# A change to a kernel

A Trainium2 kernel in raw Bass. Each change is traced through the code before it is run; then its result is given, and at the end why.

## The inputs

From the reference program:

~~~python
kernel_name = 'mk_seq_postln_d1_jaxref_r8_6f9bcb'
~~~

The reference program's inputs, by name, type and shape:

~~~text
L0_attn_x: float32 [4, 512, 256]
L0_attn_A_log: float32 [256, 16]
L0_attn_D: float32 [256]
L0_attn_W_x: float32 [96, 256]
L0_attn_W_dt: float32 [256, 64]
L0_attn_b_dt: float32 [256]
L0_ffn_router_w: float32 [256, 8]
L0_ffn_w1: float32 [8, 256, 1024]
L0_ffn_w2: float32 [8, 512, 256]
L0_ffn_w_gate: float32 [256, 1024]
L0_ffn_w_up: float32 [256, 1024]
L0_ffn_w_down: float32 [1024, 256]
~~~

## The kernel

This version passes the check below. Parts that the changes do not touch are left out, as marked.

~~~python
from contextlib import ExitStack
import numpy as np
import concourse.bass as bass
from concourse import mybir
P = 128
NB = 4
L = 512
T = NB * L
D = 256
DT = D // P
NS = 16
GC = P // NS
NG = D // GC
NQ = NG // 4
R = 64
XR = R + 2 * NS
TT = L // P
E = 8
INTER = 512
SI = 1024
NI = SI // P
NBLK = (2 * T) // P + E - 1
REGION = T + P
NLIST = E * REGION + P
ROW = D + 2
TRASH = T
EPS = 1e-5
# ... lines 28 to 31 left out
ACT = mybir.ActivationFunctionType
ALU = mybir.AluOpType
AX = mybir.AxisListType.X
ds = bass.ds
PREP = ["dp", "z0", "z1", "B", "C"]
FIRST_QUAD = ["x0", "x1", "x2", "x3"]
RING = 3
TURN = ["turn0", "turn1"]
GATES = [f"{w}{i}" for i in range(NI) for w in "gu"]
BANK = {"down0": 0, "dp": 1, "z0": 2, "z1": 1, "down1": 0, "turn0": 2, "turn1": 1, "back0": 1, "back1": 2,
        "logits": 0, "C": 1, "x0": 0, "x1": 2, "x2": 0, "x3": 2, "g0": 2, "u0": 0, "tokens": 1, "g1": 2, "u1": 0, "g2": 1, "u2": 2, "ranks": 0,
        "g3": 1, "u3": 2, "g4": 0, "u4": 1, "g5": 2, "u5": 0, "g6": 1, "u6": 2, "g7": 0, "u7": 1}
NWORK = 7
NRAW = 4
LATE = ["down0.2", "down0.3", "down0", "down1"] + [f"down1.{k}" for k in range(4)]
TENSOR_AT = {0: ["down0.2", "dp"], 1: ["down0.3", "z0"], 2: ["z1"], 3: ["turn0", "turn1"], 4: ["down1.0"],
# ... lines 48 to 51 left out
SCALAR_AT = {2: ["dp"], 3: ["z0"], 4: ["z1"], 5: ["log"], 7: ["turn0", "turn1"], 9: ["back0", "back1"], 11: ["twin"],
             12: ["logits"], 14: ["g0", "C"], 16: ["g1"], 18: ["g2"], 19: ["ex"], 20: ["g3"], 22: ["g4"], 24: ["g5"],
             26: ["g6"], 28: ["g7"]}
VECTOR_AT = {3: ["down0"], 4: ["turn0", "turn1"], 7: ["delta"], 8: ["dx"], 9: ["down1"], 10: ["back0", "back1"],
             14: ["tokens", "first"], 15: ["u0", "second"], 17: ["u1"], 18: ["ranks"], 19: ["u2", "ex"], 20: ["rows"],
             21: ["u3"], 23: ["u4"], 25: ["u5"], 27: ["u6"], 29: ["u7"]}
POOL_AT = {5: ["rstd"], 16: ["g0"], 17: ["tok"], 20: ["g2"], 21: ["scatter0"], 22: ["scatter1"], 23: ["scatter2"],
# ... lines 59 to 63 left out
SHARED_ACT = {22: 0, 24: 1, 26: 2, 28: 3}
SHARED_DVE = {23: 0, 25: 1, 27: 2, 29: 3}
LAST_QUAD_AT = 2
Y1_AT, Y0_AT = 2, 22
RT_STEPS = 21
PREP_STEPS = PREP + ["log", "delta", "dx"]
def side_steps(tables, b, n):
    for name in tables[min(b, 1)].get(n, ()):
        m = b + (1 if name in PREP_STEPS else -2 if name in LATE else -1)
        if 0 <= m < NB:
            yield m, name
LAST, REST = NB - 1, NB - 2
AFTER = ([(REST, "down0.2"), (LAST, "quad"), (REST, "down0.3"), (LAST, "turn0"), (LAST, "turn1")]
# ... lines 77 to 81 left out
DVE_GATED = (0, 1, 2, 3, 5, 7)
def count_uses():
    held, uses = [0] * NWORK, {}
    def use(m, name, k):
        held[k] += 1
        uses[m, name] = (k, held[k])
# ... lines 88 to 90 left out
    for b in range(NB):
        for n in range(NG):
            for m, name in side_steps((TENSOR_0, TENSOR_AT), b, n):
                name, _, piece = name.partition(".")
                if piece in ("", "0") and name in BANK:
                    use(m, name, BANK[name])
    k = 1
    for m, name in AFTER:
        name, _, piece = name.partition(".")
        if name != "quad" and piece in ("", "0"):
            use(m, name, k)
            k = (k + 1) % NWORK
    return uses, held
USES, HELD = count_uses()
SCAN_ACT, SETUP_ACT, SCAN_DVE, SETUP_DVE = 3, 7, 5, 9
PACK = [("wp", DT * XR), ("bcsel", 2 * P), ("bdt", DT), ("dpar", DT), ("alog", NG), ("ysel", 4 * 32),
        ("ident", P), ("rw", DT * E), ("rev", E), ("region", E), ("expert", E), ("block", NBLK)]
COL = {}
for _name, _n in PACK:
    COL[_name] = (sum(n for _, n in COL.values()) if COL else 0, _n)
NPACK = sum(n for _, n in PACK)
def program(nc, A, out):
    acc_d = nc.dram_tensor("acc_rows", [T + P, D], F32).ap()
    dd_d = nc.dram_tensor("delta_rows", [NB, 2, DT, 4, GC, 4, L], F32).ap()
    slot_d = nc.dram_tensor("slots", [NLIST, ROW], F32).ap()
    with ExitStack() as ctx:
        top = [(nc.sbuf_base + 63) // 64 * 64]
        def at(name, shape, dt=F32, offset=None):
            size = int(np.prod(shape[1:])) * (2 if dt == BF16 else 4)
            if offset is None:
                offset = top[0]
                top[0] += (size + 31) // 32 * 32
            return nc.alloc_sbuf_tensor_at(name, shape, dt, offset=offset)
        def sem(name):
            return ctx.enter_context(nc.semaphore(name))
        pk = at("pack", [P, NPACK])
        def col(name, rows=P):
            o, n = COL[name]
            return pk[0:rows, o:o + n]
        ident = col("ident")
        rev, region = col("rev"), col("region")
# ... lines 132 to 158 left out
        cnti = at("cnti", [1, 2, E], I32)
        pads = at("pads", [1, E], I32)
        btw_offset = top[0]
        btw = at("btw", [1, NBLK, E], F32, btw_offset)
        btc = at("btc", [1, 8, NBLK], F32, btw_offset + 1248)
        info = at("info", [1, 2, NBLK], I32, btw_offset + 2496)
        lgt = at("lgt", [2 * E, L], F32, btw_offset)
        top[0] = btw_offset + 2816
        rT_offset = top[0]
        rT = at("rT", [P, DT, L])
        xhi = at("xhi", [P, DT, L], F32R)
        xlo = at("xlo", [P, DT, L], F32R)
        xe_offset = top[0]
        xe = at("xe", [P, 2, TT, ROW])
        wd = at("wd", [P, NI, D])
        th_offset = top[0]
        th = at("th", [P, 2, L])
        gh = at("gh", [P, 2, L])
        act_offset = top[0]
        act = at("act", [P, NI, L])
        wg_hi = at("wg_hi", [P, 2, DT, SI], F32R)
        wg_lo = at("wg_lo", [P, 2, DT, SI], F32R)
        lower_raw = at("lower_raw", [P, 2, P], F32, th_offset)
        wg_raw = at("wg_raw", [P, 2, DT, SI], F32, act_offset)
        epoch = top[0]
        KB = 1024
        wide = [[at(f"wide_delta{k}", [P, 4, L], F32, epoch + 8 * k * KB) for k in range(RING)],
                [at(f"wide_dx{k}", [P, 4, L], F32, epoch + o * KB) for k, o in enumerate((32, 48, 64))]]
        h = at("h", [P, 4, L], F32, epoch + 24 * KB)
        rel = at("rel", [P, DT, L], F32, epoch + 56 * KB)
        lnt = at("lnt", [P, DT, L], F32, epoch + 60 * KB)
        rel_0 = at("rel_0", [P, DT, L], F32, epoch + 8 * KB)
        sel = at("sel", [P, 4, P], F32, epoch + 12 * KB)
        bb = at("bb", [P, L], F32, epoch + 14 * KB)
        hc = at("hc", [P, 8, L], F32, epoch + 72 * KB)
        xT = at("xT", [P, DT, T], F32, epoch + 88 * KB)
        cc = at("cc", [P, 2, L], F32, epoch + 104 * KB)
        top[0] = epoch + 112 * KB
        dps = at("dps", [XR, L])
        aneg = at("aneg", [P, NG])
        dp1 = at("dp1", [P, DT])
        end_scan = top[0]
        assert end_scan <= nc.sbuf_usable_end, (end_scan, nc.sbuf_usable_end)
        w1_bytes = 2 * DT * 2 * INTER * 4
        w1_offset = epoch - E // 2 * w1_bytes
        assert w1_offset == th_offset - NI * D * 4
        w1 = at("w1", [P, E, 2, DT, 2 * INTER], F32R, w1_offset)
        w2 = at("w2", [P, E, INTER // P, D], F32, epoch + 64 * KB)
        w1_raw = at("w1_raw", [P, NRAW, 2 * INTER], F32, epoch + 96 * KB)
        sg = at("sg", [P, 2, INTER], F32, epoch + 96 * KB)
        ab = at("ab", [P, 2, INTER], F32, epoch + 100 * KB)
        xb = at("xb", [P, 4, D], F32, rT_offset)
        xbT = at("xbT", [P, 2, 2, DT, P], F32R, rT_offset + 4 * KB)
        aT = at("aT", [P, 2, INTER], F32, rT_offset + 8 * KB)
        ob = at("ob", [P, 2, D], F32, xe_offset)
        top[0] = w1_offset
        fin = at("fin", [P, NB, TT, D])
        fin_o = at("fin_o", [P, NB, TT, D])
        fin_bn = at("fin_bn", [P, NB * TT, 6])
        fin_mv = at("fin_mv", [P, NB * TT, 2])
        fin_ve = at("fin_ve", [P, NB * TT])
        fin_rs = at("fin_rs", [P, NB * TT])
        fin_nb = at("fin_nb", [P, NB * TT])
        fin_half = at("fin_half", [P, NB * TT])
        assert top[0] <= w1_offset + E * w1_bytes
        bank = [ctx.enter_context(nc.psum_tensor(f"bank{k}", [P, L], F32)) for k in range(8)]
        da, b_p, yp, work = bank[0:3], bank[3], bank[4], bank[5:8]
        shared_banks = [*work, *da, b_p]
        gate_p, up_p = [bank[0], bank[2]], [bank[1], bank[3]]
        xt_p, at_p, out_p = bank[4], bank[5], bank[6:8]
        packed = sem("packed")
        x_in = sem("x_in")
        shared_in = sem("shared_in")
        down_in = sem("down_in")
        tok_in = sem("tok_in")
        lower_in = sem("lower_in")
        sel_in = sem("sel_in")
        twin_ready = sem("twin_ready")
        tok_ready = sem("tok_ready")
        const_ready = sem("const_ready")
        dconst = sem("dconst")
        full = [sem(f"work_full{k}") for k in range(NWORK)]
        drained = [sem(f"work_drained{k}") for k in range(NWORK)]
        z_exp = sem("z_exp")
        z_log = sem("z_log")
        delta_ready = sem("delta_ready")
        dx_ready = sem("dx_ready")
        kept = [sem("delta_kept"), sem("dx_kept")]
        wide_in = [[sem(f"wide_{w}_in{k}") for k in range(RING)] for w in ("delta", "dx")]
        first = {n: sem(f"first_{n}") for n in ("exp", "log", "delta", "dx")}
        first_kept = sem("first_dx_kept")
        expanded = sem("expanded")
        b_ready = sem("b_ready")
        bb_ready = sem("bb_ready")
        decay_ready = sem("decay_ready")
        bx_ready = sem("bx_ready")
        scanned = sem("scanned")
        hc_ready = sem("hc_ready")
        y_quads = sem("y_quads")
        y_taken = sem("y_taken")
        stats = sem("stats")
        bn_step = sem("bn_step")
        rs_step = sem("rs_step")
        rstd_ready = sem("rstd_ready")
        xhi_ready = sem("xhi_ready")
        picked = sem("picked")
        ex_ready = sem("ex_ready")
        rt_step = sem("rt_step")
        ent_ready = sem("ent_ready")
        scattered = sem("scattered")
        gated_ready = [sem("gated_even_ready"), sem("gated_odd_ready")]
        sums_out = sem("sums_out")
        info_ready = sem("info_ready")
        pads_ready = sem("pads_ready")
        raw_in = [sem(f"raw_in{k}") for k in range(NRAW)]
        early_in = [sem(f"early_in{e}") for e in range(E // 2)]
        hi_split = sem("hi_split")
        lo_split = sem("lo_split")
        w2_in = sem("w2_in")
        list_in = [sem(f"list_in{k}") for k in range(8)]
        rows_in = [sem(f"rows_in{k}") for k in range(4)]
        xt_full = sem("xt_full")
        xb_hi_ready = sem("xb_hi_ready")
        xbT_ready = sem("xbT_ready")
        gate_full = sem("gate_full")
        up_full = sem("up_full")
# ... lines 285 to 300 left out
        def xn_of(k):
            return xe[:, k, :, 0:D]
        def rel_of(m):
            return rel if m else rel_0
        def filled(eng, m, name):
            k, u = USES[m, name]
            eng.wait_ge(full[k], u)
            return shared_banks[k]
        def drain_of(eng, m, name):
            k, u = USES[m, name]
            eng.wait_ge(drained[k], u)
        def drained_by(instr, m, name):
            instr.then_inc(drained[USES[m, name][0]], 1)
        def wide_is_in(eng, what, k):
            eng.wait_ge(wide_in[what][k % RING], 16 * ((k - (NQ, 1)[what]) // RING + 1))
        def kept_with(m):
            return 64 * DT * m, 64 * (1 + DT * m)
        def alone(eng):
            eng.sem_inc(passed, 1)
        def blocks(eng, step):
            rounds = (NBLK - 5) // 4 - 1
            for c in range(4):
                step(0, c)
            for i in range(rounds):
                for c in range(4, 8):
                    step(i, c)
            for c in range(4 * rounds + 4, NBLK):
                step(0, c)
        @block.tensor
        def _(pe):
            def fill(m, name):
                k, u = USES[m, name]
                if u > 1:
                    pe.wait_ge(drained[k], u - 1)
                elif k == 6:
                    pe.wait_ge(bx_ready, NG * NB)
                elif k >= 3:
                    pe.wait_ge(scanned, NG * NB)
                return shared_banks[k]
            def filled_by(mm, m, name):
                mm.then_inc(full[USES[m, name][0]], 1)
            def prep(m, name):
                if name == "dp":
                    pe.wait_ge(x_in, 16 * (m + 1))
                    w = fill(m, name)
                    for k in range(DT):
                        mm = nc.tensor.matmul(w[0:XR, :], col("wp")[:, k * XR:(k + 1) * XR],
                                              xT[:, k, m * L:(m + 1) * L], start=(k == 0), stop=(k == DT - 1))
                elif name in ("z0", "z1"):
                    w = fill(m, name)
                    dt = int(name[1])
                    if dt == 0:
                        drain_of(pe, m, "dp")
                    mm = nc.tensor.matmul(w[:, :], col("bcsel")[0:R, dt * P:(dt + 1) * P], dps[0:R, :], start=True, stop=True)
                elif name == "B":
                    drain_of(pe, m, "dp")
                    if m > 0:
                        pe.wait_ge(bx_ready, NG * m)
                    nc.tensor.matmul(b_p[:, :], col("bcsel")[R:XR, 0:P], dps[R:XR, :], start=True,
                                     stop=True).then_inc(b_ready, 1)
                    return
                else:
                    w = fill(m, name)
                    mm = nc.tensor.matmul(w[:, :], col("bcsel")[R:XR, P:2 * P], dps[R:XR, :], start=True, stop=True)
                filled_by(mm, m, name)
            def sum_quad(b, k):
                pe.wait_ge(hc_ready, NG * b + 4 * k + 4)
                if k % 4 == 0 and b + k > 0:
                    pe.wait_ge(y_taken, DT * b + k // 4)
                for q in range(4):
                    mm = nc.tensor.matmul(yp[32 * q:32 * q + 32, :], col("ysel")[:, (k % 4) * 32:(k % 4) * 32 + 32],
                                          hc[:, (4 * k + q) % 8, :], start=(k % 4 == 0), stop=(k % 4 == 3))
                mm.then_inc(y_quads, 1)
            def post(m, name):
                if name in ("turn0", "turn1"):
# ... lines 376 to 379 left out
                    for t in range(2):
                        for dt in range(DT):
                            mm = nc.tensor.transpose(w[:, t * D + dt * P:t * D + (dt + 1) * P],
                                                     rT[:, dt, (2 * i + t) * P:(2 * i + t + 1) * P], ident)
                    filled_by(mm, m, name)
                elif name in ("back0", "back1"):
                    dt = int(name[4])
                    if dt == 0:
                        drain_of(pe, m, "turn1")
                    w = fill(m, name)
                    for t in range(TT):
                        mm = nc.tensor.transpose(w[:, t * P:(t + 1) * P], xe[:, 0, t, dt * P:(dt + 1) * P], ident)
                    filled_by(mm, m, name)
                elif name == "logits":
                    drain_of(pe, m, "back1")
                    w = fill(m, name)
                    terms = [(x, k) for x in (xhi, xlo) for k in range(DT)]
                    for i, (x, k) in enumerate(terms):
                        mm = nc.tensor.matmul(w[0:2 * E, :], rw[:, k, :, :].rearrange("p s e -> p (s e)"), x[:, k, :],
                                              start=(i == 0), stop=(i == len(terms) - 1))
                    filled_by(mm, m, name)
                elif name == "tokens":
                    drain_of(pe, m, "logits")
                    w = fill(m, name)
                    for t in range(TT):
                        mm = nc.tensor.transpose(w[:, t * 2 * E:(t + 1) * 2 * E], lgt[:, t * P:(t + 1) * P],
                                                 ident[0:2 * E, 0:2 * E])
                    filled_by(mm, m, name)
                elif name == "ranks":
                    pe.wait_ge(picked, m + 1)
                    w = fill(m, name)
                    flat = oh_b[:, :, :].rearrange("p t e -> p (t e)")
                    nc.tensor.matmul(w[:, 0:TT * E], lower[:, 0, :], flat, start=True, stop=True)
                    mm = nc.tensor.matmul(w[:, TT * E:2 * TT * E], lower[:, 1, :], flat, start=True, stop=True)
                    filled_by(mm, m, name)
                elif name[0] in "gu":
                    i, side = int(name[1:]), "gu".index(name[0])
                    w = fill(m, name)
                    terms = [(a, x, k) for a, x in ((wg_hi, xhi), (wg_hi, xlo), (wg_lo, xhi)) for k in range(DT)]
                    for t, (a, x, k) in enumerate(terms):
                        mm = nc.tensor.matmul(w[:, :], a[:, side, k, i * P:(i + 1) * P], x[:, k, :],
                                              start=(t == 0), stop=(t == len(terms) - 1))
                    filled_by(mm, m, name)
                else:
                    name, piece = name.split(".")
                    i, piece = int(name[4]), int(piece)
                    w = shared_banks[USES[m, name][0]] if piece else fill(m, name)
                    t = piece // 2
                    for k in range(piece % 2 * NI // 2, (piece % 2 + 1) * NI // 2):
                        if i == 0 and t == 0:
                            pe.wait_ge(gated_ready[k % 2], NI // 2 * m + k // 2 + 1)
                        mm = nc.tensor.matmul(w[:, t * D:(t + 1) * D],
                                              act[:, k, (2 * i + t) * P:(2 * i + t + 1) * P], wd[:, k, :],
                                              start=(k == 0), stop=(k == NI - 1))
                    if piece == 3:
                        filled_by(mm, m, name)
            def spread(dst, n, rows):
                dt, k, q = n // 16, n // 4 % 4, n % 4
                r = slice(32 * q, 32 * q + 32)
                return nc.tensor.matmul(dst[:, :], sel[r, k, :], rows[r, dt, :], start=True, stop=True)
            def expand(n):
                if n % 16 == 0:
                    pe.wait_ge((first["delta"], delta_ready)[n // 16], 1)
                if n >= 3:
                    pe.wait_ge(scanned, n - 2)
                spread(da[n % 3], n, rel_0).then_inc(expanded, 1)
            pe.wait_ge(packed, 16)
            for name in PREP:
                prep(0, name)
            pe.wait_ge(const_ready, SCAN_ACT)
            pe.wait_ge(sel_in, 16)
            expand(0)
            pe.wait_ge(first["dx"], 1)
            for q in range(4):
                w = fill(0, f"x{q}")
                filled_by(spread(w, q, lnt), 0, f"x{q}")
                if q < 2:
                    expand(q + 1)
            for b in range(NB):
                if b == 1:
                    pe.wait_ge(const_ready, SETUP_ACT)
                    pe.wait_ge(dconst, SETUP_DVE)
                    pe.wait_ge(down_in, 16)
                for n in range(NG):
                    if b == 0 and n > 2:
                        expand(n)
                    if n % 4 == 3 and n > 3:
                        sum_quad(b, n // 4 - 1)
                    if n == LAST_QUAD_AT and b > 0:
                        sum_quad(b - 1, NQ - 1)
                    for m, name in side_steps((TENSOR_0, TENSOR_AT), b, n):
                        (prep if name in PREP else post)(m, name)
            w1_flat = w1[:, :, :, :, :].rearrange("p e s k n -> p (e s k n)")
            w2_flat = w2[:, :, :, :].rearrange("p e k n -> p (e k n)")
            def turn_rows(i):
                pe.wait_ge(rows_in[i % 4], 16 * (i // 4 + 1))
                if i >= 1:
                    pe.wait_ge(xbT_ready, i)
                for dt in range(DT):
                    mm = nc.tensor.transpose(xt_p[:, dt * P:(dt + 1) * P], xb[:, i % 4, dt * P:(dt + 1) * P], ident)
                mm.then_inc(xt_full, 1)
            def up(i):
                expert = pe.value_load(info[0:1, 0, i:i + 1], min_val=0, max_val=E - 1)
                base = pe.snap((E - 1) * (2 * DT * 2 * INTER) - expert * (2 * DT * 2 * INTER))
                pe.wait_ge(lo_split, pe.snap(expert * DT + DT))
                alone(pe)
                pe.wait_ge(xbT_ready, i + 1)
                if i >= 2:
                    pe.wait_ge(ab_ready, i - 1)
                else:
                    for k in (3 + 2 * i, 4 + 2 * i):
                        pe.wait_ge(drained[k], HELD[k])
                for half, (dst, done) in enumerate(((gate_p, gate_full), (up_p, up_full))):
                    terms = [(k, x, w) for k in range(DT) for x, w in ((0, 0), (0, 1), (1, 0))]
                    for t, (k, x, w) in enumerate(terms):
                        mm = nc.tensor.matmul(dst[i % 2][:, :], xbT[:, i % 2, x, k, :],
                                              w1_flat[:, ds(base + ((w * DT + k) * 2 + half) * INTER, INTER)],
                                              start=(t == 0), stop=(t == len(terms) - 1))
                    mm.then_inc(done, 1)
            def turn_act(i):
                pe.wait_ge(ab_ready, i + 1)
                if i >= 1:
                    pe.wait_ge(aT_ready, i)
                for k in range(INTER // P):
                    mm = nc.tensor.transpose(at_p[:, k * P:(k + 1) * P], ab[:, i % 2, k * P:(k + 1) * P], ident)
                mm.then_inc(at_full, 1)
            def down(i):
                expert = pe.value_load(info[0:1, 0, i:i + 1], min_val=0, max_val=E - 1)
                base = pe.snap(expert * (INTER // P * D))
                pe.wait_ge(aT_ready, i + 1)
                if i >= 2:
                    pe.wait_ge(ob_ready, i - 1)
                for k in range(INTER // P):
                    mm = nc.tensor.matmul(out_p[i % 2][:, 0:D], aT[:, i % 2, k * P:(k + 1) * P],
                                          w2_flat[:, ds(base + k * D, D)], start=(k == 0), stop=(k == INTER // P - 1))
                mm.then_inc(out_full, 1)
            for m, name in AFTER:
                if name == "quad":
                    sum_quad(m, NQ - 1)
                elif (m, name) == (LAST, "down1.3"):
                    turn_rows(0)
                    post(m, name)
# ... lines 522 to 536 left out
        def _(se):
            act_ = nc.scalar.activation
            def prep(m, name):
                if name == "dp":
                    w = filled(se, m, name)
                    drained_by(act_(dps[:, :], w[0:XR, :], ACT.Copy), m, name)
                elif name in ("z0", "z1"):
                    dt = int(name[1])
                    if m > 0:
                        for k in range(2):
                            if kept_with(m - 1)[k]:
                                se.wait_ge(kept[k], kept_with(m - 1)[k])
                    w = filled(se, m, name)
                    rel = rel_of(m)
                    bias = col("bdt")[:, dt:dt + 1]
                    act_(lnt[:, dt, :], w[:, :], ACT.Abs, bias=bias)
                    drained_by(act_(rel[:, dt, :], w[:, :], ACT.Relu, bias=bias), m, name)
                elif name == "log":
                    drain_of(se, m, "z1")
                    act_(lnt[:, :, :], lnt[:, :, :], ACT.Exp, scale=-1.0).then_inc(z_exp, 1)
                    se.wait_ge(z_exp, m + 1)
                    act_(lnt[:, :, :], lnt[:, :, :], ACT.Ln, bias=1.0).then_inc(z_log, 1)
                else:
                    w = filled(se, m, name)
                    if m >= 2:
                        se.wait_ge(hc_ready, NG * (m - 1))
                    drained_by(act_(cc[:, m % 2, :], w[:, :], ACT.Copy), m, name)
            def post(m, name):
                if name in ("turn0", "turn1"):
# ... lines 566 to 570 left out
                    for t in range(2):
                        a = act_(xe[:, 0, 2 * i + t, 0:D], w[:, t * D:(t + 1) * D], ACT.Identity,
                                 bias=nbias[:, 2 * i + t:2 * i + t + 1], scale=rstd[:, 2 * i + t:2 * i + t + 1])
                    drained_by(a, m, name)
                elif name == "twin":
                    drain_of(se, m, "turn1")
                    if m > 0:
                        if m == LAST:
                            se.wait_ge(sums_out, 16 * NB)
                        else:
                            drain_of(se, m - 1, "down1")
                    act_(xn_of(1), xn_of(0), ACT.Copy).then_inc(twin_ready, 1)
                elif name in ("back0", "back1"):
                    dt = int(name[4])
                    w = filled(se, m, name)
                    act_(xhi[:, dt, :], w[:, :], ACT.Copy).then_inc(xhi_ready, 1)
                elif name == "logits":
                    w = filled(se, m, name)
                    drained_by(act_(lgt[:, :], w[0:2 * E, :], ACT.Copy), m, name)
                elif name == "ex":
                    se.wait_ge(picked, m + 1)
                    act_(ex[:, :], gap[:, :], ACT.Exp).then_inc(ex_ready, 1)
                else:
                    i = int(name[1:])
# ... lines 595 to 597 left out
                    if i >= 2:
                        se.wait_ge(gated_ready[i % 2], NI // 2 * m + i // 2)
                    act_(gh[:, i % 2, :], w[:, :], ACT.Copy, scale=0.5)
                    drained_by(act_(th[:, i % 2, :], w[:, :], ACT.Tanh, scale=0.5), m, name)
            se.wait_ge(packed, 16)
            act_(aneg[:, :], col("alog"), ACT.Exp).then_inc(const_ready, 1)
            act_(rw[:, :, 0, :], col("rw").rearrange("p (k e) -> p k e", e=E), ACT.Copy).then_inc(const_ready, 1)
            se.wait_ge(lower_in, 16)
            act_(lower[:, :, :], lower_raw[:, :, :], ACT.Copy).then_inc(const_ready, 1)
            for name in ("dp", "z0", "z1"):
                prep(0, name)
            drain_of(se, 0, "z1")
            for dt in range(DT):
                act_(lnt[:, dt, :], lnt[:, dt, :], ACT.Exp, scale=-1.0).then_inc((first["exp"], z_exp)[dt], 1)
            for dt in range(DT):
                se.wait_ge((first["exp"], z_exp)[dt], 1)
                act_(lnt[:, dt, :], lnt[:, dt, :], ACT.Ln, bias=1.0).then_inc((first["log"], z_log)[dt], 1)
            se.wait_ge(b_ready, 1)
            act_(bb[:, :], b_p[:, :], ACT.Copy).then_inc(bb_ready, 1)
            act_(ex[:, :], col("alog")[:, 0:TT], ACT.Exp)
            se.wait_ge(dconst, SCAN_DVE)
            for b in range(NB):
                for n in range(NG):
                    k, q = (NG * b + n) // 4, n % 4
                    decay = da[(NG * b + n) % 3][:, :]
                    if b == 0:
                        se.wait_ge(expanded, n + 1)
                        delta = decay
                    else:
                        wide_is_in(se, 0, k)
                        se.wait_ge(scanned, NG * b + n - 2)
                        delta = wide[0][k % RING][:, q, :]
                    act_(decay, delta, ACT.Exp, scale=aneg[:, n:n + 1]).then_inc(decay_ready, 1)
                    if b + n == 0:
                        prep(0, "C")
                    for m, name in side_steps((SCALAR_0, SCALAR_AT), b, n):
                        (prep if name in PREP_STEPS else post)(m, name)
                    if b == 0 and n in SHARED_ACT:
                        side, k = divmod(SHARED_ACT[n], DT)
                        se.wait_ge(shared_in, 16)
                        act_(wg_hi[:, side, k, :], wg_raw[:, side, k, :], ACT.Copy).then_inc(const_ready, 1)
            def split(j):
                e, k = divmod(j, DT)
                if e < E // 2:
                    se.wait_ge(early_in[e], 16)
                    if e < 2:
                        se.wait_ge(scanned, NG * NB)
                    else:
                        se.wait_ge(decay_ready, NG * NB)
                    raw = w1[:, E - 1 - e, 1, k, :].bitcast(F32)
                else:
                    se.wait_ge(raw_in[(j - E) % NRAW], 16 * ((j - E) // NRAW + 1))
                    filled(se, LAST, "u7" if e < 6 else "down1")
                    raw = w1_raw[:, (j - E) % NRAW, :]
                act_(w1[:, E - 1 - e, 0, k, :], raw, ACT.Copy).then_inc(hi_split, 1)
            for j in range(4):
                split(j)
            for name in ("turn0", "turn1", "back0", "back1", "logits"):
                post(LAST, name)
            split(4)
            for name in ("g0", "twin", "g1", "ex"):
                post(LAST, name)
            for j in range(5, E):
                split(j)
            for i in range(2, NI):
                post(LAST, f"g{i}")
            for j in range(E, 12):
                split(j)
            def rows(i):
                se.wait_ge(xt_full, i + 1)
                if i >= 2:
                    se.wait_ge(up_full, i - 1)
                act_(xbT[:, i % 2, 0, :, :].rearrange("p k t -> p (k t)"), xt_p[:, 0:D],
                     ACT.Copy).then_inc(xb_hi_ready, 1)
            def silu(i):
                se.wait_ge(gate_full, i + 1)
                if i >= 2:
                    se.wait_ge(ab_ready, i - 1)
                else:
                    se.wait_ge(lo_split, E + NRAW + 1)
                act_(sg[:, i % 2, :], gate_p[i % 2][:, :], ACT.Silu).then_inc(sg_ready, 1)
            def scale(i):
                se.wait_ge(out_full, i + 1)
                se.wait_ge(list_in[i % 8], 16 * (i // 8 + 1))
                if i >= 2:
                    se.wait_ge(added, 16 * (i - 1))
                if i == 0:
                    se.wait_ge(sums_out, 16 * (NB + 1))
                act_(ob[:, i % 2, :], out_p[i % 2][:, 0:D], ACT.Copy,
                     scale=lst[:, i % 8, 1:2]).then_inc(ob_ready, 1)
            rows(0)
            rows(1)
            for j in range(12, DT * E):
                split(j)
            silu(0)
            for i in range(NBLK):
                if i + 2 < NBLK:
                    rows(i + 2)
                if i + 1 < NBLK:
                    silu(i + 1)
# ... lines 698 to 700 left out
            for b in range(NB - 1):
                se.wait_ge(fin_rstd, b + 1)
                for t in range(TT):
                    j = b * TT + t
                    a = act_(fin_o[:, b, t, :], fin[:, b, t, :], ACT.Identity,
                             bias=fin_nb[:, j:j + 1], scale=fin_rs[:, j:j + 1])
                a.then_inc(fin_ready, 1)
        @block.vector
        def _(ve_):
            tt = nc.vector.tensor_tensor
            chain = {"k": 0}
            def prep(m, name):
                if name == "delta":
                    ve_.wait_ge(z_log, m + 1)
                    tt(out=rel[:, :, :], in0=rel[:, :, :], in1=lnt[:, :, :], op=ALU.add).then_inc(delta_ready, 1)
                else:
                    ve_.wait_ge(delta_ready, m + 1)
                    ve_.wait_ge(x_in, 16 * (m + 1))
                    tt(out=lnt[:, :, :], in0=rel[:, :, :], in1=xT[:, :, m * L:(m + 1) * L],
                       op=ALU.mult).then_inc(dx_ready, 1)
            def drive(k):
                b = k // NQ
                ve_.wait_ge(b_ready, b + 1)
                wide_is_in(ve_, 1, k)
                at_ = wide[1][k % RING]
                wide_b = b_p[:, :].unsqueeze(1).to_broadcast([P, 4, L])
                tt(out=at_[:, :, :], in0=at_[:, :, :], in1=wide_b, op=ALU.mult).then_inc(bx_ready, 8 if k == 1 else 4)
            def drive_first(q):
                ve_.wait_ge(bb_ready, 1)
                w = filled(ve_, 0, f"x{q}")
                drained_by(tt(out=wide[1][0][:, q, :], in0=w[:, :], in1=bb[:, :], op=ALU.mult), 0, f"x{q}")
            def scan(b, n):
                ve_.wait_ge(decay_ready, NG * b + n + 1)
                if NG * b + n < 4:
                    drain_of(ve_, 0, f"x{n}")
                else:
                    ve_.wait_ge(bx_ready, NG * b + n + 1)
                if NG * b + n >= 4:
                    ve_.wait_ge(hc_ready, NG * b + n - 3)
                nc.vector.tensor_tensor_scan(out=h[:, n % 4, :], data0=da[(NG * b + n) % 3][:, :],
                                             data1=wide[1][(NG * b + n) // 4 % RING][:, n % 4, :],
                                             initial=0.0, op0=ALU.mult, op1=ALU.add).then_inc(scanned, 1)
            def take_y(b, dt):
                ve_.wait_ge(y_quads, NQ * b + 4 * dt + 4)
                nc.vector.scalar_tensor_tensor(out=rT[:, dt, :], in0=xT[:, dt, b * L:(b + 1) * L],
                                               scalar=dp1[:, dt:dt + 1], in1=yp[:, :], op0=ALU.mult,
                                               op1=ALU.add).then_inc(y_taken, 1)
            def post(m, name):
                def link(instr):
                    chain["k"] += 1
                    instr.then_inc(rt_step, 1)
                    ve_.wait_ge(rt_step, RT_STEPS * m + chain["k"])
                def per_token(ap):
                    return ap.unsqueeze(2).to_broadcast([P, TT, E])
                def per_expert(ap):
                    return ap.unsqueeze(1).to_broadcast([P, TT, E])
# ... lines 757 to 835 left out
            def gate(m, i):
                drain_of(ve_, m, f"u{i}")
                tt(out=act[:, i, :], in0=act[:, i, :], in1=gh[:, i % 2, :],
                   op=ALU.mult).then_inc(gated_ready[i % 2], 1)
# ... lines 840 to 845 left out
            tt(out=rw[:, :, 1, :], in0=col("rw").rearrange("p (k e) -> p k e", e=E),
               in1=rw[:, :, 0, :].bitcast(F32), op=ALU.subtract).then_inc(dconst, 1)
            ve_.wait_ge(x_in, 16)
            for dt in range(DT):
                ve_.wait_ge((first["log"], z_log)[dt], 1)
                tt(out=rel_0[:, dt, :], in0=rel_0[:, dt, :], in1=lnt[:, dt, :],
                   op=ALU.add).then_inc((first["delta"], delta_ready)[dt], 1)
                ve_.wait_ge((first["delta"], delta_ready)[dt], 1)
                tt(out=lnt[:, dt, :], in0=rel_0[:, dt, :], in1=xT[:, dt, 0:L],
                   op=ALU.mult).then_inc((first["dx"], dx_ready)[dt], 1)
            ve_.wait_ge(dconst, SCAN_DVE)
            for b in range(NB):
                if b == 1:
                    ve_.wait_ge(dconst, SETUP_DVE)
                for n in range(NG):
# ... lines 861 to 871 left out
                    if b == 0 and n in SHARED_DVE:
                        side, k = divmod(SHARED_DVE[n], DT)
                        ve_.wait_ge(const_ready, SCAN_ACT + SHARED_DVE[n] + 1)
                        tt(out=wg_lo[:, side, k, :], in0=wg_raw[:, side, k, :],
                           in1=wg_hi[:, side, k, :].bitcast(F32), op=ALU.subtract).then_inc(dconst, 1)
            def split(j):
                e, k = divmod(j, DT)
                ve_.wait_ge(hi_split, j + 1)
                at_ = w1[:, E - 1 - e, :, k, :]
                raw = at_[:, 1, :].bitcast(F32) if e < E // 2 else w1_raw[:, (j - E) % NRAW, :]
                tt(out=at_[:, 1, :], in0=raw, in1=at_[:, 0, :].bitcast(F32), op=ALU.subtract).then_inc(lo_split, 1)
            split(0)
            split(1)
# ... lines 885 to 900 left out
            def info_link(instr):
                blk["k"] += 1
                instr.then_inc(info_step, 1)
                ve_.wait_ge(info_step, blk["k"])
            def by_expert(ap):
                return ap.unsqueeze(1).to_broadcast([1, NBLK, E])
            def by_block(ap):
                return ap.unsqueeze(2).to_broadcast([1, NBLK, E])
# ... lines 909 to 942 left out
            def rows_lo(i):
                ve_.wait_ge(xb_hi_ready, i + 1)
                at_ = xbT[:, i % 2, :, :, :].rearrange("p s k t -> p s (k t)")
                tt(out=at_[:, 1, :], in0=xt_p[:, 0:D], in1=at_[:, 0, :].bitcast(F32),
                   op=ALU.subtract).then_inc(xbT_ready, 1)
            def gated(i):
                ve_.wait_ge(sg_ready, i + 1)
                ve_.wait_ge(up_full, i + 1)
                if i >= 2:
                    ve_.wait_ge(at_full, i - 1)
                else:
                    ve_.wait_ge(lo_split, E + NRAW + 2)
                tt(out=ab[:, i % 2, :], in0=up_p[i % 2][:, :], in1=sg[:, i % 2, :], op=ALU.mult).then_inc(ab_ready, 1)
            def turned(i):
                ve_.wait_ge(at_full, i + 1)
                if i >= 2:
                    ve_.wait_ge(out_full, i - 1)
                nc.vector.tensor_copy(aT[:, i % 2, :], at_p[:, :]).then_inc(aT_ready, 1)
# ... lines 961 to 989 left out
        def _(po):
# ... lines 991 to 1000 left out
                                 op0=ALU.mult).then_inc(rs_step, 1)
                po.wait_ge(rs_step, 2 * k + 2 + own)
                alone(po)
                po.tensor_tensor(out=nbias[:, r], in0=nbias[:, r], in1=rstd[:, r], op=ALU.mult).then_inc(done, 1)
            def post(m, name):
                if name == "rstd":
                    po.wait_ge(stats, 2 * (m + 1))
                    if m > 0:
                        drain_of(po, m - 1, "turn1")
                    rstd_of(0, TT, rstd_ready, m, (mv, ve, mhalf, rstd, nbias))
                elif name == "tok":
                    if m > 0:
                        po.wait_ge(scattered, 128 * m)
                    po.tensor_copy(xe[:, :, :, D:D + 1].squeeze(3).bitcast(I32),
                                   tok[:, m, :].unsqueeze(1).to_broadcast([P, 2, TT])).then_inc(tok_ready, 1)
                elif name[0] == "g":
                    i = int(name[1:])
                    drain_of(po, m, f"u{i}")
                    alone(po)
                    po.tensor_tensor(out=act[:, i, :], in0=act[:, i, :], in1=gh[:, i % 2, :],
                                     op=ALU.mult).then_inc(gated_ready[i % 2], 1)
                else:
                    k, t = divmod(int(name[7:]), TT)
                    if k + t == 0:
                        po.wait_ge(tok_ready, m + 1)
                    if k == 1:
                        po.wait_ge(twin_ready, m + 1)
                    po.wait_ge(ent_ready, m + 1)
                    alone(po)
                    po.indirect_dma_start(out=slot_d, in_=xe[:, k, t, :], in_offset=None,
                                          out_offset=bass.IndirectOffsetOnAxis(ap=pos[:, m, k, t:t + 1], axis=0)
                                          ).then_inc(scattered, 16)
            po.wait_ge(dconst, 2)
            for b in range(NB):
                if b == 1:
                    po.wait_ge(tok_in, 16)
                for n in range(NG):
                    po.wait_ge(scanned, NG * b + n + 1)
                    if n == 0:
                        drain_of(po, b, "C")
                    if NG * b + n >= 8:
                        po.wait_ge(y_quads, NQ * b + (n - 8) // 4 + 1)
                    alone(po)
                    po.tensor_tensor(out=hc[:, n % 8, :], in0=h[:, n % 4, :], in1=cc[:, b % 2, :],
                                     op=ALU.mult).then_inc(hc_ready, 1)
                    for m, name in side_steps((POOL_0, POOL_AT), b, n):
                        post(m, name)
            post(LAST, "rstd")
            post(LAST, "tok")
            for j in range(2 * TT):
                post(LAST, f"scatter{j}")
            for i in range(NI):
                if i not in DVE_GATED:
                    post(LAST, f"g{i}")
            def add(i):
                po.wait_ge(ob_ready, i + 1)
                if i >= 1:
                    po.wait_ge(added, 16 * i)
                alone(po)
                po.indirect_dma_start(out=acc_d, in_=ob[:, i % 2, :], in_offset=None, compute_op=ALU.add,
                                      out_offset=bass.IndirectOffsetOnAxis(ap=lst[:, i % 8, 0:1].bitcast(I32), axis=0)
                                      ).then_inc(added, 16)
            po.wait_ge(sums_out, 16 * (NB + 1))
            for i in range(NBLK - 1):
                add(i)
            add(NBLK - 1)
            po.memset(fin_half[:, :], -0.5).then_inc(rs_step, 1)
# ... lines 1068 to 1071 left out
        def _(sp):
            sp.dma_start(pk[:, :], A["pack"]).then_inc(packed, 16)
            sp.dma_start(xT[:, :, 0:L], A["xT"][:, :, 0:L]).then_inc(x_in, 16)
            sp.dma_start(sel[:, :, :], A["sel"]).then_inc(sel_in, 16)
            sp.dma_start(lower_raw[:, :, :], A["lower"]).then_inc(lower_in, 16)
            sp.dma_start(tok[:, :, :], A["tok"]).then_inc(tok_in, 16)
            def rows_to(m, what, dt, done):
                for q in range(4):
                    sp.dma_start(dd_d[m, what, dt].rearrange("k c q l -> q (k c) l")[q],
                                 (rel, lnt)[what][32 * q:32 * q + 32, dt, :]).then_inc(done, 16)
            def keep(m, what):
                sp.wait_ge((delta_ready, dx_ready)[what], m + 1)
                for dt in range(DT):
                    rows_to(m, what, dt, kept[what])
            def load_wide(k, what):
                b, c = divmod(k, NQ)
                if b == 0 and c < 4:
                    sp.wait_ge(first_kept, 64)
                else:
                    sp.wait_ge(kept[what], kept_with(b)[what])
                if what == 1 and k >= RING:
                    sp.wait_ge(scanned, 4 * (k - RING + 1))
                if what == 0 and k >= NQ + RING - 1:
                    sp.wait_ge(decay_ready, 4 * (k - RING + 1))
                sp.dma_start(wide[what][k % RING][:, :, :].rearrange("p q l -> p (q l)"),
                             dd_d[b, what, c // 4, c % 4].rearrange("c q l -> c (q l)").unsqueeze(0)
                             .to_broadcast([NS, GC, 4 * L])).then_inc(wide_in[what][k % RING], 16)
            def rows_of(table, m):
                return table[m * L:(m + 1) * L, :].rearrange("(t p) d -> p t d", p=P)
            def store(m):
                src = gh[:, :, :].rearrange("p i (t d) -> p (i t) d", d=D) if m < REST else xn_of(1)
                drain_of(sp, m, "down1")
                alone(sp)
                sp.dma_start(rows_of(acc_d, m), src).then_inc(sums_out, 16)
            sp.wait_ge(first["dx"], 1)
            rows_to(0, 1, 0, first_kept)
            load_wide(1, 1)
# ... lines 1109 to 1111 left out
            def load_x(b):
                sp.wait_ge(x_in, 16 * b)
                sp.dma_start(xT[:, :, b * L:(b + 1) * L], A["xT"][:, :, b * L:(b + 1) * L]).then_inc(x_in, 16)
            load_x(1)
            def load_early(e):
                sp.dma_start(w1[:, E - 1 - e, 1, :, :].bitcast(F32), A["w1"][:, e, :, :]).then_inc(early_in[e], 16)
            def load_piece(j):
                if j >= E + NRAW:
                    sp.wait_ge(lo_split, j - NRAW + 1)
                sp.dma_start(w1_raw[:, (j - E) % NRAW, :],
                             A["w1"][:, j // DT, j % DT, :]).then_inc(raw_in[(j - E) % NRAW], 16)
            def load_w2(lo_, hi_):
                sp.dma_start(w2[:, lo_:hi_, :, :], A["w2"][:, lo_:hi_, :, :]).then_inc(w2_in, 16)
            for k in range(RING, NQ * NB):
# ... lines 1126 to 1131 left out
                if k == 5:
                    sp.dma_start(wd[:, :, :], A["wd"]).then_inc(down_in, 16)
                    sp.dma_start(acc_d[T:T + P, :], A["empty"][:, 0:D]).then_inc(sums_out, 16)
                    sp.dma_start(slot_d[E * REGION:NLIST, :], A["empty"]).then_inc(padded, 16)
                if b == 0 and c >= 6:
                    keep(1, c - 6)
                if k == 7:
# ... lines 1139 to 1162 left out
            def pad(e):
                row = sp.value_load(pads[0:1, e:e + 1], min_val=0, max_val=E * REGION - P)
                sp.dma_start(slot_d[ds(row, P), :], A["empty"]).then_inc(padded, 16)
# ... lines 1166 to 1168 left out
            def list_row(i):
                return sp.value_load(info[0:1, 1, i:i + 1], min_val=0, max_val=NLIST - P)
            def fetch(i):
                row = list_row(i)
                if i >= 4:
                    sp.wait_ge(xt_full, i - 3)
                if i >= 8:
                    sp.wait_ge(added, 16 * (i - 7))
                alone(sp)
                sp.dma_start(xb[:, i % 4, :], slot_d[ds(row, P), 0:D]).then_inc(rows_in[i % 4], 16)
                sp.dma_start(lst[:, i % 8, :], slot_d[ds(row, P), D:ROW]).then_inc(list_in[i % 8], 16)
# ... lines 1180 to 1201 left out
def kernel(**inputs):
# ... lines 1203 to 1206 left out
    def tiles(a):
        return np.ascontiguousarray(a.reshape(-1, P, a.shape[-1]).transpose(1, 0, 2))
    a_log = np.asarray(inputs["L0_attn_A_log"]).reshape(DT, 4, 4, GC, NS).transpose(4, 3, 0, 2, 1).reshape(P, NG)
    parts = {
        "wp": tiles(w_x.T).reshape(P, -1),
        "bdt": np.asarray(inputs["L0_attn_b_dt"]).reshape(DT, P).T,
        "dpar": np.asarray(inputs["L0_attn_D"]).reshape(DT, P).T,
        "alog": a_log,
        "rw": tiles(np.asarray(inputs["L0_ffn_router_w"])).reshape(P, -1),
# ... lines 1216 to 1229 left out
    for name, v in (("rev", E - np.arange(E)), ("region", REGION * np.arange(E)), ("expert", np.arange(E)),
                    ("block", np.arange(NBLK))):
        parts[name] = np.tile(v.astype(np.float32), (P, 1))
    sel = np.zeros((P, 4, P), np.float32)
# ... lines 1234 to 1253 left out
    args = {n: nc.dram_tensor(f"in_{n}", a.shape, mybir.dt.from_np(a.dtype), kind="ExternalInput").ap()
            for n, a in arrays.items()}
    out = nc.dram_tensor("out", (T, D), F32, kind="ExternalOutput").ap()
# ... lines 1257 to 1260 left out
~~~

## The check

Each version is built for the chip and then run in the instruction-level simulator with its race detector on. The run must end, and the outputs must be finite and agree with the reference within bounds. A version can fail by a data race, a semaphore race, a deadlock, NaN or inf, wrong values, a read of memory that it has not written, or a refusal by the build. The simulator fills memory that was never written with NaN and refuses most reads of bytes that still belong to an earlier tile. The race detector takes semaphore waits and drains, with what follows from them, as order. Queue order serves between TensorE's matmuls and transposes, except in the row-tile case below; on another engine it does not order a compute instruction's write after an earlier compute instruction's read, whatever the distance. It also counts as data races, when nothing orders them, two engines on one PSUM bank and 32-partition quadrant, reads included; two matmuls from different row tiles of one tiling mode into one bank and quadrant; and two Pool instructions in which different Q7 cores both read or both write the same 16 partitions, the cores being counted from each operand's start partition. A wait on an engine's compute instruction covers its earlier compute instructions. Most reads of SBUF or PSUM bytes last written under another tensor's name are refused, padding included.

## Change 1, to the kernel above

~~~diff
--- before.py
+++ after.py
@@ -189,6 +189,7 @@
         lnt = at("lnt", [P, DT, L], F32, epoch + 60 * KB)
         rel_0 = at("rel_0", [P, DT, L], F32, epoch + 8 * KB)
         sel = at("sel", [P, 4, P], F32, epoch + 12 * KB)
+        sel_r = at("sel_r", [P, 4, P], F32R, th_offset + KB)
         bb = at("bb", [P, L], F32, epoch + 14 * KB)
         hc = at("hc", [P, 8, L], F32, epoch + 72 * KB)
         xT = at("xT", [P, DT, T], F32, epoch + 88 * KB)
@@ -248,6 +249,8 @@
         first = {n: sem(f"first_{n}") for n in ("exp", "log", "delta", "dx")}
         first_kept = sem("first_dx_kept")
         expanded = sem("expanded")
+        first_hi = sem("first_hi")
+        first_lo = sem("first_lo")
         b_ready = sem("b_ready")
         bb_ready = sem("bb_ready")
         decay_ready = sem("decay_ready")
@@ -433,16 +436,22 @@
                                               start=(k == 0), stop=(k == NI - 1))
                     if piece == 3:
                         filled_by(mm, m, name)
-            def spread(dst, n, rows):
+            def spread(dst, n, parts):
                 dt, k, q = n // 16, n // 4 % 4, n % 4
                 r = slice(32 * q, 32 * q + 32)
-                return nc.tensor.matmul(dst[:, :], sel[r, k, :], rows[r, dt, :], start=True, stop=True)
+                for t, (which, rows) in enumerate(parts):
+                    mm = nc.tensor.matmul(dst[:, :], which[r, k, :], rows[r, dt, :], start=(t == 0),
+                                          stop=(t == len(parts) - 1))
+                return mm
             def expand(n):
-                if n % 16 == 0:
-                    pe.wait_ge((first["delta"], delta_ready)[n // 16], 1)
+                if n == 0:
+                    pe.wait_ge(first["delta"], 1)
+                elif n == 4 or n == 16:
+                    pe.wait_ge(first_lo, n // 16 + 1)
                 if n >= 3:
                     pe.wait_ge(scanned, n - 2)
-                spread(da[n % 3], n, rel_0).then_inc(expanded, 1)
+                parts = [(sel, rel_0)] if n < 4 else [(sel_r, xhi), (sel_r, xlo)]
+                spread(da[n % 3], n, parts).then_inc(expanded, 1)
             pe.wait_ge(packed, 16)
             for name in PREP:
                 prep(0, name)
@@ -452,7 +461,7 @@
             pe.wait_ge(first["dx"], 1)
             for q in range(4):
                 w = fill(0, f"x{q}")
-                filled_by(spread(w, q, lnt), 0, f"x{q}")
+                filled_by(spread(w, q, [(sel, lnt)]), 0, f"x{q}")
                 if q < 2:
                     expand(q + 1)
             for b in range(NB):
@@ -630,6 +639,10 @@
                     act_(decay, delta, ACT.Exp, scale=aneg[:, n:n + 1]).then_inc(decay_ready, 1)
                     if b + n == 0:
                         prep(0, "C")
+                        act_(sel_r[:, :, :], sel[:, :, :], ACT.Copy).then_inc(first_hi, 1)
+                    if b == 0 and n < DT:
+                        se.wait_ge((first["delta"], delta_ready)[n], 1)
+                        act_(xhi[:, n, :], rel_0[:, n, :], ACT.Copy).then_inc(first_hi, 1)
                     for m, name in side_steps((SCALAR_0, SCALAR_AT), b, n):
                         (prep if name in PREP_STEPS else post)(m, name)
                     if b == 0 and n in SHARED_ACT:
@@ -1031,6 +1044,10 @@
                                           out_offset=bass.IndirectOffsetOnAxis(ap=pos[:, m, k, t:t + 1], axis=0)
                                           ).then_inc(scattered, 16)
             po.wait_ge(dconst, 2)
+            for dt in range(DT):
+                po.wait_ge(first_hi, dt + 2)
+                po.tensor_tensor(out=xlo[:, dt, :], in0=rel_0[:, dt, :], in1=xhi[:, dt, :].bitcast(F32),
+                                 op=ALU.subtract).then_inc(first_lo, 1)
             for b in range(NB):
                 if b == 1:
                     po.wait_ge(tok_in, 16)
~~~

### Trace

1. The diff, hunk by hunk.
 - Allocation: `sel_r`, [P, 4, P] F32R, 2048 bytes at `th_offset + KB`.
 - Semaphores: `first_hi`, `first_lo`.
 - `spread`: takes a list of (stationary, moving) pairs and accumulates them into one `dst`.
 - `expand`: new waits on `first_lo` at n = 4 and n = 16. The `delta_ready` wait at n = 16 goes. For n >= 4 the operands are `sel_r` with `xhi` and `xlo`, into `da[n % 3]`.
 - The `x{q}` spreads: one pair, `(sel, lnt)`, as before.
 - Scalar, b = 0: writes `sel_r` at n = 0 and `xhi[:, n, :]` at n = 0 and 1, with three increments of `first_hi`.
 - Pool, before its loop: two subtractions into `xlo`, with two increments of `first_lo`.

2. Do the bytes of `sel_r` belong to something live? `th` is [P, 2, 512] F32, so it spans th_offset to +4096. `lower_raw` is 2*128*4 = 1024 bytes at th_offset, so it ends at +1024, where `sel_r` starts. `sel_r` ends at +3072, before `gh` at +4096. `wg_raw` starts at act_offset, beyond `gh`, and `wd` ends at th_offset. In b = 0 a post step such as `g0` would get m = -1, which `0 <= m` rejects, so no `g0` writes `th` then. Overlap in time is left only with `th` and later with `w1` and `fin`.

3. First later write of `th`: Scalar `g0` at b = 1, n = 14. Could PE still be reading `sel_r`? Scalar executed `se.wait_ge(expanded, n + 1)` with n = 31, so `expanded` was 32 and every expand had completed. The `w1` loads and `fin` come far later, behind the scan or after it. Part of the SP order is left out, but `load_early` cannot sensibly precede the consumption of `wg_hi`, `wd` and `act`, which lie in the same range. The `th` case closes on `expanded`.

4. `xhi` and `xlo` in b = 0. They follow `rT`, and the aliases there (`xb`, `xbT`, `aT`) belong to the last phase. Their other writer is `back0`/`back1` at b = 1, n = 9 or 10. Scalar's `xhi` write then follows `expanded` >= 32. Pool's read of `xhi` completed before `first_lo` reached 2, which PE awaited at expand(16), so that read is also ordered. Vector's `xlo` write in `back0` is partly left out, but Vector passed `decay_ready` for n = 31 before b = 1, and that decay waited for `expanded` 32. PE's reads and Pool's write of `xlo` are behind it.

5. Semaphore count of `first_hi`. At b = 0, n = 0: `sel_r` gives 1, then `xhi[:, 0]` gives 2. At n = 1: `xhi[:, 1]` gives 3. Pool waits `dt + 2`, which is 2 and then 3. All increments come from one FIFO engine, so value 2 means `sel_r` and `xhi[0]` are both done. No other increment can meet those waits.

6. `first_lo`: Pool raises it to 1 after `xlo[0]` and to 2 after `xlo[1]`. PE waits `n // 16 + 1`: n = 4 gives 1, n = 16 gives 2. Expands 4 to 15 have dt = 0 and read `xhi[0]`, `xlo[0]`, `sel_r`. The wait for 1 implies Pool's wait for `first_hi` 2, so all three are written. Expands 16 to 31 use dt = 1, which rests on 2 and 3. Expands 0 to 3 read `sel` and `rel_0[0]` behind `first["delta"]`. The removed `delta_ready` wait guarded `rel_0[1]`, which PE no longer reads.

7. Does Scalar read `sel` before its DMA lands? Scalar has no `sel_in` wait. At n = 0 it waits for `expanded` 1; expand(0) is issued after PE's `pe.wait_ge(sel_in, 16)`. The order holds through PE. Its reads of `rel_0[n]` wait for `first["delta"]` at n = 0 and `delta_ready` >= 1 at n = 1, Vector's increments for exactly those halves. The next `delta_ready` increment is Vector's side step, later on the same engine.

8. `rel_0` (epoch + 8 to 12 KB) and `sel` (12 to 14 KB) lie under `wide_delta1` (8 to 16 KB). Could a DMA overwrite them before the new reads? `load_wide(k, 0)` starts at k = 8: buffer 2, at 16 KB. k = 9 uses buffer 0, at 0 to 8 KB. k = 10 uses buffer 1 and waits `decay_ready` >= 4*(10-3+1) = 32. Decay 31 waited for `expanded` 32, which passed `first_lo` 2, so both Pool subtractions had read `rel_0`. Scalar's reads come before decay 31 on the same engine, and a wait covers earlier ones. Both kinds of read are covered.

9. Is there a cycle? Pool blocks on `first_hi` 3, which needs Scalar at n = 1, thus `expanded` 2. PE issues expand(0), x0, expand(1), x1, expand(2), x2, x3; the drains of x0 and x1 come from Vector `drive_first`, which needs `bb_ready`, set by Scalar before its loop. expand(3) needs `scanned` 1, which needs decay 0 and the x0 drain. Scans 0 to 3 wait for nothing from Pool. expand(4) waits for `first_lo` 1 and `scanned` 2. Scan 4 needs `hc_ready` 1, and Pool gets there after its two subtractions, needing `scanned` 1 and the drain of `C`, which Scalar performs at n = 0. Scalar's new `delta_ready` wait is met in Vector's setup loop, itself fed by earlier `first["log"]`, `z_log` and `x_in`. `SCALAR_0` is left out, but it is untouched and Scalar's new waits need nothing later. No cycle appears.

10. PSUM and row tiles. Both matmuls of a spread have the same rows `32*q` and the same bank: start True then False, stop False then True. No other PE instruction falls between them. The next user of the bank, expand(n + 3), has another row tile (q shifts by 3), and waits for `scanned` n + 1, so the earlier pair, the decay and the scan are complete. That wait covers a two-matmul group as well as one.

11. Operand legality. Both operands are F32R in the new pairs and both F32 in the old. `sel_r` and `xhi` are written by an activation Copy into F32R, as `xhi` already is. Pool writes F32R `xlo` from two F32 views in SBUF, with no PSUM operand. Vector does the same form in `lo_split`; for Pool this is a new output dtype, and the Trainium skill does not say that it is barred. A K = 32 row tile with F32R is also new here; the skill's note on float32r concerns the column group, and the output uses all 128 columns.

12. The new Pool subtraction lacks the `alone(po)` that precedes the other printed Pool `tensor_tensor` calls. `alone` only increments `passed`; the `tok` copy has a wait with no `alone`. Nothing printed makes it an ordering. Both subtractions start at partition 0 on all operands, so each Q7 core stays on its own 16 partitions.

13. Values. `sel` is built from zeros in partly omitted lines; as a selector its entries are 0 or 1 and survive rounding. `xhi + xlo` carries the residual of delta, so the product error is only that of rounding the low part. The scheme matches the hi/lo split of the router logits. The contribution of row n is unchanged: same `r`, same k, same dt.

14. Weighing. All races traced close through `first_lo`, `expanded` and `decay_ready`. The riskiest new access is Pool's read of `rel_0` under `wide_delta1`, closed by `decay_ready` >= 32 through expand(16)'s `first_lo` wait. What remains is whether the build accepts F32R from Pool and F32R row tiles. The forecast is a pass.

Verdict before the run: it passes the check (chance of passing: 77 in 100).

### Result

The version passed the check. It also gave the right result on a Trainium2 chip.

## Why change 1 passed

A near version failed with a data race:

~~~text
RaceCondition: Single-core race (core 0)
WRITE(wide_delta2_97) without proper synchronization with prior op READ(sel_r_106) which is PE instruction #68, but this WRITE is only synchronized with PE instructions through #62. The current op is SDMA packets on HWDGE queue of SP (qSPDynamicHW) engines 0,1,2,3,4,5,6,7,8,9,10,11,12,13,14,15 (#43 on engine 0).
Prior Instruction I-243 :  PE Matmult out=[dt.float32@bank2_set:[[512, 128], [1, 512]]] in=[dt.float32r@xlo_85_set+512:[[1024, 32], [1, 512]], dt.float32r@sel_r_106_set+128:[[512, 32], [1, 128]]] start_tensor_calc=False stop_tensor_calc=True tile_size=(32, 128) tile_position=(0, 0)  update:S[expanded]++1
[cut]
~~~

From that version to this one:

~~~diff
--- before.py
+++ after.py
@@ -190,5 +190,5 @@
         rel_0 = at("rel_0", [P, DT, L], F32, epoch + 8 * KB)
         sel = at("sel", [P, 4, P], F32, epoch + 12 * KB)
-        sel_r = at("sel_r", [P, 4, P], F32R, epoch + 24 * KB - 8 * KB)
+        sel_r = at("sel_r", [P, 4, P], F32R, th_offset + KB)
         bb = at("bb", [P, L], F32, epoch + 14 * KB)
         hc = at("hc", [P, 8, L], F32, epoch + 72 * KB)
~~~

The change could most easily have broken where it puts `sel_r`, because expands 4 to 31 read it through most of b = 0. At `th_offset + KB` it fills bytes 1024 to 3072 of the `th` range. `lower_raw` ends at 1024 and `gh` starts at 4096. The next writer of those bytes is Scalar's Tanh into `th`, in `g0` at b = 1, n = 14. Before that, Scalar has passed `se.wait_ge(expanded, n + 1)` with n = 31, so all 32 expands are complete.

The near version put `sel_r` at epoch + 16 KB, in the first 2 KB of the 8 KB buffer `wide_delta2`. In `load_wide`, k = 8 targets buffer 8 % 3 = 2. The guard `if what == 0 and k >= NQ + RING - 1` starts at k = 10, so that load waits only for `kept[0]` at 128, which does not cover the later expands. The message names this pair. Its read uses `xlo` at +512 (dt = 1) and `sel_r` at +128 (k = 1) with tile row 0, so it is expand(20), into `bank2`. The DMA was ordered only through PE #62, and the read is #68.

The deciding rule comes from the message and the printed waits: a DMA that overwrites reused bytes needs a wait that covers their last read by another engine's compute instruction. `rel_0` and `sel` under `wide_delta1` have one, because k = 10 waits for `decay_ready` 32.

The trace in hindsight. The forecast was right. Steps 2 and 3 decided it, by placing `sel_r` inside `th` and closing the next write with `expanded` at 32. Step 8 computed that k = 8 fills buffer 2 at 16 KB and that k = 10 has the decay guard; it did not say that k = 8 lacks it, and buffer 2 is the slot that failed in the near version.

Step 3 is false where it puts the `load_early` targets with "`wg_hi`, `wd` and `act`, which lie in the same range". `load_early(e)` for e = 0 to 3 writes `w1` slots 7 to 4, which run from epoch to epoch + 64 KB. `sel_r` lies in slot 0, written by splits 14 and 15.

The result settles step 11's doubts: F32R output from Pool and F32R row tiles with K = 32 were accepted.

To carry over. When a new long-lived buffer is laid over reused SBUF, find the next writer of exactly those bytes and check that its wait covers the last read; in a buffer ring, evaluate the guard for each first load, since the first trips may skip it.
